# A change to a kernel

A Trainium2 kernel in raw Bass. Each change is traced through the code before it is run; then its result is given, and at the end why.

## The inputs

The reference program's inputs, by name, type and shape:

~~~text
x: float32 [8, 100, 256]
ctx_1024: float32 [8, 361, 256]
L0_xattn_Wq: float32 [256, 256]
L0_xattn_bq: float32 [256]
L0_xattn_Wk: float32 [256, 256]
L0_xattn_bk: float32 [256]
L0_xattn_Wv: float32 [256, 256]
L0_xattn_bv: float32 [256]
L0_xattn_Wp: float32 [256, 256]
L0_xattn_bp: float32 [256]
L0_ffn_ln_gamma: float32 [256]
L0_ffn_ln_beta: float32 [256]
L0_ffn_router_w: float32 [8, 256]
L0_ffn_gate_up_w: float32 [8, 1536, 256]
L0_ffn_down_w: float32 [8, 256, 768]
L0_ffn_shared_gate_up_w: float32 [512, 256]
L0_ffn_shared_down_w: float32 [256, 256]
L1_xattn_W: float32 [256, 256]
L1_xattn_b: float32 [256]
L1_ffn_router_w: float32 [8, 256]
L1_ffn_w1: float32 [8, 256, 1024]
L1_ffn_b1: float32 [8, 1024]
L1_ffn_w2: float32 [8, 1024, 256]
L1_ffn_b2: float32 [8, 256]
~~~

## The kernel

This version passes the check below. Parts that the changes do not touch are left out, as marked.

~~~python
import math
from collections import namedtuple
from contextlib import ExitStack
import numpy as np
import concourse.bass as bass
from concourse import mybir
NB, TOK, C = 8, 100, 256
KEYS = 361
HEADS = 16
HD = C // HEADS
KC = 2
P = 128
NE = 8
# ... lines 14 to 21 left out
TOPK = 2
TILES = (TOPK * NB * TOK + NE * (P - 1)) // P
SLOTS = TILES * P
# ... lines 25 to 36 left out
CONST = [("ident", P), ("headmask", KC * KV), ("earlier", P), ("ones", P), ("expert_m", NB * NE),
         ("tile_edge", NE * (TILES // 2)), ("tile_no", TILES), ("cap_base", NB * NE), ("spare_row", NB), ("minus_half", 1), ("eps", 1),
# ... lines 39 to 45 left out
def constants():
# ... lines 47 to 56 left out
    c["tile_edge"][:] = np.tile(P * np.arange(TILES // 2), NE)
    c["tile_no"][:] = np.arange(TILES)
# ... lines 59 to 63 left out
def after(eng, sem, n):
    if isinstance(n, int) and n <= 0:
        return
    eng.wait_ge(sem, n)
# ... lines 68 to 71 left out
Beat = namedtuple("Beat", "n half pair")
# ... lines 73 to 78 left out
kv_done kvm_ready q_transposed qT_ready attn_done den_recip attn_scaled q_plus_bv o_ready o_transposed oT_ready
proj_done x_plus_bp x1_ready
mv1 rstd1 n1_ready mv2 rstd2 n2_ready scaled_by_gamma nrm_ready nrm_kept nrm_transposed nrmT_ready
# ... lines 82 to 85 left out
xg_even xg_odd xg_transposed xgT_ready gu_done silu_done h_ready h_transposed hT_lo hT_hi down_done y_copied y_even y_odd
# ... lines 87 to 89 left out
av_done x3_ready st4 mv4 ve4 rstd4 xn4_made xn4_ready xn4_transposed xn4T_ready
r_logitsT_done r_logitsT_copied r_logits_done r_centred r_exponentials r_hots r_rank_done
r_pick r_slots_ready r_scattered
w1_even w1_odd w2_even w2_odd xe_even xe_odd xe_transposed xeT_ready up1_done gelu_done down1_done yT_ready yT_transposed
y1_copied y1_even y1_odd z_even z_odd out_ready out_stored
""".split()
Sems = namedtuple("Sems", SEMS)
def two_layers(nc, x_d, ctx_d, proj_w_d, bias_d, rows_d, routers_d, shared_w_d, experts_d, wx_d, bx_d,
# ... lines 98 to 102 left out
    with ctx:
# ... lines 104 to 202 left out
        over_edge = sb("over_edge", NE * (TILES // 2))
# ... lines 204 to 208 left out
        tile_cmp = sb("tile_cmp", TILES * NE, rows=1)
        tile_expert = sb("tile_expert", TILES, rows=1)
        tile_off = sb("tile_off", TILES, i32, rows=1)
        slots0 = sb("slots0", TOPK * NB, u32, rows=TOK)
        slots1 = sb("slots1", 2 * NB, u32, rows=TOK)
        psum = ctx.enter_context(nc.psum_tensor("psum", [P, 8 * BANK], f32))
        def bank(n, cols=BANK, rows=P, at=0):
# ... lines 216 to 227 left out
        def _(sp):
# ... lines 229 to 250 left out
            after(sp, s.proj_done, NB)
            after(sp, s.nrm_ready, NB)
# ... lines 253 to 260 left out
            with sp.Fori(0, TILES // 2 - 1, 1) as j:
# ... lines 262 to 265 left out
            after(sp, s.down_done, TILES)
# ... lines 267 to 297 left out
            for n in range(NB):
                after(sp, s.out_ready, n + 1)
                sp.dma_start(out_d[n, :, :], row(x_sb, n)).then_inc(s.out_stored, 16)
            sp.wait_ge(s.out_stored, 16 * NB)
        @block.gpsimd
        def _(pool):
            def tt(out, a, b, op):
                return nc.gpsimd.tensor_tensor(out, a, b, op)
            after(pool, s.consts_in, 16)
            zeros = const("zero")
            pool.dma_start(xg_dram.rearrange("(p s) c -> p s c", p=P),
                           zeros.unsqueeze(1).to_broadcast([P, SLOTS // P, C])).then_inc(s.zeroed, 16)
            pool.dma_start(xe_dram[0:NE * CAP, :].rearrange("(p s) c -> p s c", p=NE * CAP // 10),
                           zeros[0:NE * CAP // 10, :].unsqueeze(1).to_broadcast([NE * CAP // 10, 10, C])).then_inc(s.zeroed, 16)
            def inverse_deviation(kind, b, mv_sem, ve_sem, rstd_sem):
                after(pool, mv_sem, b.n + 1)
                tt(ve[kind][:, :], mv[kind][:, 1:2], const("eps", TOK), ALU.add).then_inc(ve_sem, 1)
                pool.wait_ge(ve_sem, b.n + 1)
                tt(rstd[kind][:, :], ve[kind][:, :], const("minus_half", TOK), ALU.pow).then_inc(rstd_sem, 1)
            def beat_a(a, b, c, nxt):
# ... lines 318 to 324 stand in the diff
                    after(pool, s.kq_max, a.n + 1)
                    tt(split(kq, 4 * HEADS), split(kq, 4 * HEADS), each(kq_m[:, :], HD), ALU.subtract).then_inc(s.kq_centered, 1)
                if c:
# ... lines 328 to 335 stand in the diff
                    nc.gpsimd.tensor_copy(row(rows_sb, c.n), nrm).then_inc(s.nrm_kept, 1)
                if a:
                    after(pool, s.kq_recip, a.n + 1)
                    after(pool, s.q_transposed, a.n)
                    after(pool, s.q_plus_bv, a.n)
                    tt(split(q_sb, HEADS), split(kqe[0:TOK, 3 * C:4 * C], HEADS),
                       each(kq_r[0:TOK, 3 * HEADS:4 * HEADS], HD), ALU.mult).then_inc(s.q_ready, 1)
                    after(pool, s.o_ready, a.n)
                    pool.wait_ge(s.q_ready, a.n + 1)
                    tt(q_bv, q_sb, rows4[0:TOK, 0:C], ALU.add).then_inc(s.q_plus_bv, 1)
            inverse_deviation(0, beat(0, 0), s.mv0, s.ve0, s.rstd0)
            after(pool, s.attn_w_in, 48)
            beat_a(beat(0, 0), None, None, beat(0, 1))
            beat_a(beat(0, 1), beat(0, 0), None, beat(0, 2))
            with pool.Fori(0, NB // 2 - 2, 1) as j:
                for k in range(2):
                    beat_a(beat(j, k + 2), beat(j, k + 1), beat(j, k), beat(j, k + 3))
            for k in range(NB - 2, NB + 2):
                beat_a(beat(0, k) if k < NB else None, beat(0, k - 1) if k - 1 < NB else None, beat(0, k - 2),
                       beat(0, k + 1) if k + 1 < NB else None)
            pool.wait_ge(s.zeroed, 32)
            pool.wait_ge(s.nrm_kept, NB)
            pool.wait_ge(s.slots_ready, 2)
            for n in range(NB):
                for k in range(TOPK):
# ... lines 361 to 368 stand in the diff
                after(pool, s.x2_ready, n - 1)
                for k in range(TOPK):
                    nc.gpsimd.indirect_dma_start(
                        out=yg[b.half][:, k * C:(k + 1) * C], out_offset=None, in_=yg_dram,
                        in_offset=bass.IndirectOffsetOnAxis(ap=slots0[:, k * NB + n:k * NB + n + 1], axis=0)
                    ).then_inc((s.yg_even, s.yg_odd)[b.half], 16)
                inverse_deviation(3, b, s.mv3, s.ve3, s.rstd3)
                if n:
                    inverse_deviation(4, beat(0, n - 1), s.mv4, s.ve4, s.rstd4)
            inverse_deviation(4, beat(0, NB - 1), s.mv4, s.ve4, s.rstd4)
            pool.wait_ge(s.zeroed, 32)
            pool.wait_ge(s.xn4_ready, NB)
            pool.wait_ge(s.r_slots_ready, 2)
            for n in range(NB):
# ... lines 383 to 390 stand in the diff
                nc.gpsimd.indirect_dma_start(
                    out=z_sb[b.half], out_offset=None, in_=ye_dram,
                    in_offset=bass.IndirectOffsetOnAxis(ap=slots1[:, NB + n:NB + n + 1], axis=0)
                ).then_inc((s.z_even, s.z_odd)[b.half], 16)
        @block.scalar
# ... lines 396 to 401 stand in the diff
                    after(act, s.kq_done, a.n)
# ... lines 403 to 409 stand in the diff
                    after(act, s.vr_ready, a.n)
                    copy(v_sb, bank(2, KCH * C, KR)).then_inc(s.v_copied, 1)
                    after(act, s.kq_centered, a.n + 1)
                    after(act, s.kv_done, a.n)
                    after(act, s.q_ready, a.n)
                    after(act, s.kq_sum, a.n)
                    nc.scalar.activation(kqe, kq, ACT.Exp).then_inc(s.kq_exp, 1)
                if b:
                    after(act, s.q_transposed, b.n + 1)
                    after(act, s.attn_done, b.n)
                    copy(qT, bank(5, KC * TOK)).then_inc(s.qT_ready, 1)
                if c:
                    after(act, s.nrm_transposed, c.n + 1)
                    copy(split(rowsT[:, :], KC)[:, :, ds(c.n * TOK, TOK)], split(bank(4, KC * TOK), KC)).then_inc(s.nrmT_ready, 1)
            beat_a(beat(0, 0), None, None)
            beat_a(beat(0, 1), beat(0, 0), None)
            with act.Fori(0, NB // 2 - 1, 1) as j:
                for k in range(2):
                    beat_a(beat(j, k + 2), beat(j, k + 1), beat(j, k))
            beat_a(None, beat(0, NB - 1), beat(0, NB - 2))
# ... lines 430 to 433 left out
            act.wait_ge(s.centred, 1)
            nc.scalar.activation(be["exp"][:, :], be["cent"][:, :], ACT.Exp).then_inc(s.exponentials, 1)
            act.wait_ge(s.gap, 1)
            nc.scalar.activation(tb["egap"][:, :], tb["gap"][:, :], ACT.Exp).then_inc(s.gap_exp, 1)
            act.wait_ge(s.nrm_kept, NB)
            for m, h in enumerate(SHARED_ORDER):
                for g in range(KC):
                    after(act, s.sh_up_done, KC * m + g + 1)
                    after(act, s.sh_hid, KC * (m - 1) + g + 1)
                    nc.scalar.activation(sh_sg[:, g * HT:(g + 1) * HT], bank(4 * h + 2 * g, HT), ACT.Silu).then_inc(s.sh_silu, 1)
            def tile(i, last):
                for j3 in range(3):
                    after(act, s.gu_done, 3 * i.n + j3 + 1)
                    after(act, s.h_ready, 3 * i.n + j3 - 2)
                    nc.scalar.activation(sg[:, j3 * C:(j3 + 1) * C], bank(j3, C), ACT.Silu).then_inc(s.silu_done, 1)
                if last:
                    result(last)
                after(act, s.h_transposed, 2 * i.n + 2)
                after(act, s.down_done, i.n)
                copy(hT[:, FF0 // 2:], bank(4, FF0 // 2)).then_inc(s.hT_hi, 1)
# ... lines 454 to 460 stand in the diff
            tile(beat(0, 0), None)
            with act.Fori(0, TILES // 2 - 1, 1) as j:
                for k in range(1, 3):
                    tile(beat(j, k), beat(j, k - 1))
            tile(beat(0, TILES - 1), beat(0, TILES - 2))
            result(beat(0, TILES - 1))
            act.wait_ge(s.wx_in, 32)
            def beat_c(a, b, c):
                if b:
                    after(act, s.xn3_transposed, b.n + 1)
                    after(act, s.q1_done, b.n)
                    copy(xn3T, bank(4, KC * TOK)).then_inc(s.xn3T_ready, 1)
                    after(act, s.q1_done, b.n + 1)
                    after(act, s.score_done, b.n)
                    for g in range(KC):
                        nc.scalar.activation(q1T[:, g * TOK:(g + 1) * TOK], bank(5, TOK, at=g * TOK), ACT.Identity,
                                             bias=bx[:, g:g + 1]).then_inc(s.q1T_ready, 1)
                if a:
                    after(act, s.kT_done, a.n + 1)
                    after(act, s.score_done, a.n - 1)
# ... lines 481 to 494 left out
                if c:
                    after(act, s.xn4_transposed, c.n + 1)
                    copy(split(rowsT[:, :], KC)[:, :, ds(c.n * TOK, TOK)], split(bank(4, KC * TOK), KC)).then_inc(s.xn4T_ready, 1)
            beat_c(beat(0, 0), None, None)
            beat_c(beat(0, 1), beat(0, 0), None)
            with act.Fori(0, NB // 2 - 1, 1) as j:
                for k in range(2):
                    beat_c(beat(j, k + 2), beat(j, k + 1), beat(j, k))
            beat_c(None, beat(0, NB - 1), beat(0, NB - 2))
            beat_c(None, None, beat(0, NB - 1))
            for h in range(2):
                after(act, s.r_logitsT_done, h + 1)
                copy(logitsT[:, h * HT:(h + 1) * HT], bank(h, HT, NE)).then_inc(s.r_logitsT_copied, 1)
            act.wait_ge(s.r_centred, 1)
            nc.scalar.activation(be["exp"][:, :], be["cent"][:, :], ACT.Exp).then_inc(s.r_exponentials, 1)
            act.wait_ge(s.small_in, 16 * 4)
            def expert(e, last):
                for j8 in range(FC1):
                    after(act, s.up1_done, FC1 * e.n + j8 + 1)
                    after(act, s.down1_done, e.n)
                    nc.scalar.activation(hidT[:, j8 * CAP:(j8 + 1) * CAP], bank(j8 % 3, CAP), ACT.Gelu,
                                         bias=b1[:, ds(e.n * FC1 + j8, 1)]).then_inc(s.gelu_done, 1)
                if last:
                    result1(last)
# ... lines 519 to 525 stand in the diff
                              split(y1[e.half], 2)).then_inc(stored, 16)
            expert(beat(0, 0), None)
            with act.Fori(0, NE // 2 - 1, 1) as j:
                for k in range(1, 3):
                    expert(beat(j, k), beat(j, k - 1))
            expert(beat(0, NE - 1), beat(0, NE - 2))
            result1(beat(0, NE - 1))
        @block.vector
        def _(dve):
            def tt(out, a, b, op):
                return nc.vector.tensor_tensor(out, a, b, op)
            def reduce(out, in_, op):
                return nc.vector.tensor_reduce(out, in_, AX.X, op)
            def moments(kind, b, src, st_sem, mv_sem):
                nc.vector.bn_stats(bn[kind][:, :], src).then_inc(st_sem, 1)
                after_alone(dve, st_sem, b.n + 1)
                nc.vector.bn_aggr(mv[kind][:, :], bn[kind][:, :]).then_inc(mv_sem, 1)
            def normalise(kind, b, out, src, mv_sem, rstd_sem):
                dve.wait_ge(mv_sem, b.n + 1)
                after(dve, rstd_sem, b.n + 1)
                return nc.vector.tensor_scalar(out, src, mv[kind][:, 0:1], rstd[kind][:, :], ALU.subtract, ALU.mult)
            def first_norm_moments(b):
                moments(0, b, row(x_sb, b.n), s.st0, s.mv0)
            def first_norm(b):
                after(dve, s.xn_transposed, b.n)
                normalise(0, b, xn, row(x_sb, b.n), s.mv0, s.rstd0).then_inc(s.xn_ready, 1)
            for t in ctxT:
                nc.vector.memset(split(t, KC)[:, :, KEYS:KCH * KR], 0.0).then_inc(s.zero_pad, 1)
            nc.vector.memset(split(xnT, KC)[:, :, TOK:KR], 0.0).then_inc(s.zero_pad, 1)
            nc.vector.memset(hots[:, NB * NE:], 0.0).then_inc(s.zero_pad, 1)
            nc.vector.memset(zero8[:, :], 0.0).then_inc(s.zero_pad, 1)
            after(dve, s.x_in, 16)
            first_norm_moments(beat(0, 0))
            first_norm(beat(0, 0))
            after(dve, s.attn_w_in, 48)
            after(dve, s.consts_in, 16)
            def beat_a(a, b, c, nxt):
                if c:
                    after(dve, s.attn_done, c.n + 1)
                    num = split(bank(7, KC * KV, TOK), KC)
                    nc.vector.reciprocal(split(den[:, :], KC), num[:, :, P:KV]).then_inc(s.den_recip, 1)
                    dve.wait_ge(s.den_recip, c.n + 1)
# ... lines 568 to 574 stand in the diff
                if nxt:
                    first_norm_moments(nxt)
                if a:
                    after(dve, s.kq_done, a.n + 1)
                    after(dve, s.kq_exp, a.n)
                    tt(kq, bank(0, 4 * C, KR), bias4[0:KR, :], ALU.add).then_inc(s.kq_biased, 1)
                if nxt:
                    first_norm(nxt)
                if a:
                    dve.wait_ge(s.kq_biased, a.n + 1)
                    reduce(kq_m[:, :], split(kq, 4 * HEADS), ALU.max).then_inc(s.kq_max, 1)
                if c:
                    after(dve, s.proj_done, c.n + 1)
                    after(dve, s.x_plus_bp, c.n + 1)
                    tt(row(x_sb, c.n), bank(6, C, TOK), xbp, ALU.add).then_inc(s.x1_ready, 1)
                    after_alone(dve, s.x1_ready, c.n + 1)
                    moments(1, c, row(x_sb, c.n), s.st1, s.mv1)
                    normalise(1, c, n1, row(x_sb, c.n), s.mv1, s.rstd1).then_inc(s.n1_ready, 1)
                    dve.wait_ge(s.n1_ready, c.n + 1)
                    moments(2, c, n1, s.st2, s.mv2)
                if b:
                    after(dve, s.kv_done, b.n + 1)
# ... lines 597 to 603 stand in the diff
                    reduce(kq_s[:, :], split(kqe, 4 * HEADS), ALU.add).then_inc(s.kq_sum, 1)
                    dve.wait_ge(s.kq_sum, a.n + 1)
                    after(dve, s.q_ready, a.n)
                    nc.vector.reciprocal(kq_r[:, :], kq_s[:, :]).then_inc(s.kq_recip, 1)
                    dve.wait_ge(s.kq_recip, a.n + 1)
                    after(dve, s.v_copied, a.n + 1)
                    after(dve, s.kv_done, a.n)
                    vr_v = vr.rearrange("p (c g n) -> p c g n", c=KCH, g=KC)
                    for g in range(KC):
                        per_head = split(kq_r[:, 0:KCH * HEADS], KCH)[:, :, g * HG:(g + 1) * HG]
                        tt(vr_v[:, :, g, 0:P].rearrange("p c (h d) -> p c h d", h=HG),
                           split(v_sb, KCH)[:, :, g * P:(g + 1) * P].rearrange("p c (h d) -> p c h d", h=HG),
                           per_head.unsqueeze(3).to_broadcast([KR, KCH, HG, HD]), ALU.mult)
                        last = nc.vector.tensor_copy(vr_v[:, :, g, P:KV], per_head)
                    last.then_inc(s.vr_ready, 1)
            beat_a(beat(0, 0), None, None, beat(0, 1))
            beat_a(beat(0, 1), beat(0, 0), None, beat(0, 2))
            with dve.Fori(0, NB // 2 - 2, 1) as j:
                for k in range(2):
                    beat_a(beat(j, k + 2), beat(j, k + 1), beat(j, k), beat(j, k + 3))
# ... lines 624 to 662 left out
            then(tt(split(over_edge[:, :], NE), each(rank[:, NB * NE:], TILES // 2), split(const("tile_edge"), NE), ALU.is_gt))
# ... lines 664 to 673 left out
            then(tt(split(tile_cmp[:, :], TILES), each(const("tile_no", 1), NE),
                    tiles_scan[0:1, :].unsqueeze(1).to_broadcast([1, TILES, NE]), ALU.is_ge))
            then(reduce(tile_expert[:, :], split(tile_cmp[:, :], TILES), ALU.add))
# ... lines 677 to 701 left out
            with dve.Fori(0, TILES // 2 - 1, 1) as j:
                for k in range(1, 3):
                    tile(beat(j, k), beat(j, k + 1))
            tile(beat(0, TILES - 1), None)
            def beat_c(a, b, c, nxt):
# ... lines 707 to 711 left out
                if nxt:
                    gathered = (s.yg_even, s.yg_odd)[nxt.half]
                    after(dve, gathered, 32 * (nxt.pair + 1))
# ... lines 715 to 750 left out
            beat_c(None, beat(0, NB - 1), beat(0, NB - 2), None)
            probabilities(s.r_logits_done, s.r_centred, s.r_exponentials)
            first_largest("probs", "top1", "hot1")
            nc.vector.tensor_copy(hots[:, 0:NB * NE], be["hot1"][:, :]).then_inc(s.r_hots, 1)
            then(tt(be["pick2"][:, :], be["hot1"][:, :], const("cap_base", TOK), ALU.mult))
            then(reduce(tb["base"][:, :], by_token("pick2"), ALU.add))
            after(dve, s.r_rank_done, 1)
            tt(be["pick1"][:, :], be["hot1"][:, :], bank(3, NB * NE, TOK), ALU.mult).then_inc(s.r_pick, 1)
            dve.wait_ge(s.r_pick, 1)
            then(reduce(tb["pos"][:, :], by_token("pick1"), ALU.add))
            then(nc.vector.tensor_scalar(tb["kept"][:, :], tb["pos"][:, :], float(CAP), None, ALU.is_lt))
            then(tt(tb["raw"][:, :], tb["base"][:, :], tb["pos"][:, :], ALU.add))
            then(tt(tb["rel"][:, :], tb["raw"][:, :], const("spare_row", TOK), ALU.subtract))
            then(tt(tb["relk"][:, :], tb["rel"][:, :], tb["kept"][:, :], ALU.mult))
            tt(slots1[:, 0:NB], tb["relk"][:, :], const("spare_row", TOK), ALU.add).then_inc(s.r_slots_ready, 1)
            nc.vector.scalar_tensor_tensor(slots1[:, NB:], tb["pos"][:, :], float(CAP - 1), tb["base"][:, :],
                                           ALU.min, ALU.add).then_inc(s.r_slots_ready, 1)
            then(tt(tb["w"][:, :], tb["top1"][:, :], tb["kept"][:, :], ALU.mult))
            def next_rows1(e):
                after(dve, s.xe_transposed, e.n + 1)
                after(dve, s.up1_done, FC1 * e.n)
# ... lines 772 to 778 stand in the diff
            dve.wait_ge(s.small_in, 16 * 4)
            next_rows1(beat(0, 0))
            with dve.Fori(0, NE - 1, 1) as j:
                e, nxt = Beat(j, 0, 0), Beat(j + 1, 0, 0)
                next_rows1(nxt)
                down1(e)
            down1(beat(0, NE - 1))
            for n in range(NB):
                b = beat(0, n)
                after(dve, (s.z_even, s.z_odd)[b.half], 16 * (b.pair + 1))
                nc.vector.scalar_tensor_tensor(row(x_sb, n), z_sb[b.half], tb["w"][:, n:n + 1], row(x_sb, n),
                                               ALU.mult, ALU.add).then_inc(s.out_ready, 1)
        @block.tensor
        def _(pe):
            mm, tr = nc.tensor.matmul, nc.tensor.transpose
            after(pe, s.consts_in, 16)
            def weight(n, k):
                return proj_w[:, (n * KC + k) * C:(n * KC + k + 1) * C]
            def keys(half, k, c):
                return split(ctxT[half], KC)[:, k, c * KR:(c + 1) * KR]
            def transpose_rows(bank_no, src, rows=TOK):
                for g in range(KC):
                    last = tr(bank(bank_no, rows, at=g * rows), src[:, g * P:(g + 1) * P], ident[0:rows, 0:rows])
                return last
            pe.wait_ge(s.zero_pad, 5)
# ... lines 804 to 810 stand in the diff
                    after(pe, s.kq_biased, a.n)
                    for c3 in range(KCH):
                        for k in range(KC):
                            mm(bank(0, C, KR, at=c3 * C), keys(a.half, k, c3), weight(1, k), start=k == 0, stop=k == KC - 1)
                    after(pe, s.xnT_ready, a.n + 1)
                    for k in range(KC):
                        last = mm(bank(0, C, KR, at=KCH * C), xnT[:, k * KR:(k + 1) * KR], weight(0, k), start=k == 0, stop=k == KC - 1)
                    last.then_inc(s.kq_done, 1)
                if c:
                    after(pe, s.o_ready, c.n + 1)
                    after(pe, s.qT_ready, c.n + 1)
                    transpose_rows(5, o_sb).then_inc(s.o_transposed, 1)
                if a:
                    after(pe, s.v_copied, a.n)
                    for c3 in range(KCH):
                        for k in range(KC):
                            last = mm(bank(2, C, KR, at=c3 * C), keys(a.half, k, c3), weight(2, k), start=k == 0, stop=k == KC - 1)
                        if c3 == 0 and c:
                            project(c)
                    last.then_inc(s.v_done, 1)
                elif c:
                    project(c)
                if b:
                    after(pe, s.vr_ready, b.n + 1)
                    after(pe, s.x1_ready, b.n)
                    for g in range(KC):
                        for c3 in range(KCH):
                            rows = KR if c3 < KCH - 1 else KLAST
                            last = mm(bank(6, KV, at=g * KV), kqe[0:rows, c3 * C + g * P:c3 * C + (g + 1) * P],
                                      vr[0:rows, (c3 * KC + g) * KV:(c3 * KC + g + 1) * KV], start=c3 == 0, stop=c3 == KCH - 1)
                    last.then_inc(s.kv_done, 1)
                    after(pe, s.q_ready, b.n + 1)
                    after(pe, s.oT_ready, b.n)
                    transpose_rows(5, q_sb).then_inc(s.q_transposed, 1)
                    after(pe, s.kvm_ready, b.n + 1)
                    after(pe, s.qT_ready, b.n + 1)
                    after(pe, s.attn_scaled, KC * b.n)
                    for g in range(KC):
                        last = mm(bank(7, KV, TOK, at=g * KV), qT[:, g * TOK:(g + 1) * TOK], kvm[:, g * KV:(g + 1) * KV], start=True, stop=True)
                    last.then_inc(s.attn_done, 1)
# ... lines 851 to 857 stand in the diff
                after(pe, s.kvm_ready, c.n + 1)
                for k in range(KC):
                    last = mm(bank(6, C, TOK), oT[:, k * TOK:(k + 1) * TOK], weight(3, k), start=k == 0, stop=k == KC - 1)
                last.then_inc(s.proj_done, 1)
            beat_a(beat(0, 0), None, None)
            beat_a(beat(0, 1), beat(0, 0), None)
            with pe.Fori(0, NB // 2 - 1, 1) as j:
                for k in range(2):
                    beat_a(beat(j, k + 2), beat(j, k + 1), beat(j, k))
            beat_a(None, beat(0, NB - 1), beat(0, NB - 2))
            beat_a(None, None, beat(0, NB - 1))
            def route(which, logitsT_done, logitsT_copied, logits_done):
                for h in range(2):
                    for k in range(KC):
                        last = mm(bank(h, HT, NE), routers[:, (which * KC + k) * NE:(which * KC + k + 1) * NE],
                                  rowsT[:, k * NT + h * HT:k * NT + (h + 1) * HT], start=k == 0, stop=k == KC - 1)
                    last.then_inc(logitsT_done, 1)
                after(pe, logitsT_copied, 2)
                for n in range(NB):
                    last = tr(bank(2, NE, TOK, at=n * NE), logitsT[:, n * TOK:(n + 1) * TOK], ident[0:NE, 0:NE])
                last.then_inc(logits_done, 1)
            def ranks(done):
                for n in range(NB):
                    mm(bank(3, (NB - n) * NE, at=(n + 1) * NE), const("ones", TOK),
                       hots[:, n * NE:(n + 1) * NE].unsqueeze(1).to_broadcast([TOK, NB - n, NE]),
# ... lines 883 to 889 stand in the diff
                for g in range(KC):
                    for part in range(2):
                        o = bank(4 * h + 2 * g + part, HT)
                        for k in range(KC):
                            at = k * 2 * FFS + part * FFS + g * P
                            last = mm(o, shared_w[:, at:at + P], rowsT[:, k * NT + h * HT:k * NT + (h + 1) * HT], start=k == 0, stop=k == KC - 1)
                    last.then_inc(s.sh_up_done, 1)
            shared_up(SHARED_ORDER[0])
            after(pe, s.both_hot, 1)
            ranks(s.rank_done)
            after(pe, s.rank_copied, 1)
            shared_up(SHARED_ORDER[1])
            for n in range(NB):
                after(pe, s.sh_hid, 2 * KC)
                after(pe, s.x1s_ready, n - 3)
                for k in range(KC):
                    last = mm(bank(n % 4, C, TOK), sh_hT[:, k * NT + n * TOK:k * NT + (n + 1) * TOK],
                              shared_w[:, KC * 2 * FFS + k * C:KC * 2 * FFS + (k + 1) * C], start=k == 0, stop=k == KC - 1)
                last.then_inc(s.sh_down_done, 1)
            def rows_in(i):
                after(pe, (s.xg_even, s.xg_odd)[i.half], 16 * (i.pair + 1))
                after(pe, s.xgT_ready, i.n)
                transpose_rows(6, xg[i.half], P).then_inc(s.xg_transposed, 1)
            def gate_up(i):
                off = pe.value_load(tile_off[0:1, ds(i.n, 1)], min_val=0, max_val=(NE - 1) * EW)
                after(pe, s.xgT_ready, i.n + 1)
                for j3 in range(3):
                    after(pe, s.h_ready, 3 * i.n + j3 - 2)
                    for k in range(KC):
                        last = mm(bank(j3), xgT[:, k * P:(k + 1) * P], wres[:, ds(off + (k * GU + j3 * BANK), BANK)], start=k == 0, stop=k == KC - 1)
                    last.then_inc(s.gu_done, 1)
                return off
            def down(i):
# ... lines 923 to 929 stand in the diff
            def transpose_hidden(i):
                for half in range(2):
                    after(pe, (s.hT_lo, s.hT_hi)[half], i.n)
                    for m in range(FC0 // 2):
                        k = half * (FC0 // 2) + m
                        after(pe, s.h_ready, 3 * i.n + k // 2 + 1)
                        last = tr(bank(3 + half, P, at=m * P), h_sb[:, k * P:(k + 1) * P], ident)
                    last.then_inc(s.h_transposed, 1)
            after(pe, s.tile_off, 1)
            after(pe, s.experts_in, 16 * NE)
            after(pe, s.x1s_ready, NB)
            rows_in(beat(0, 0))
            gate_up(beat(0, 0))
            transpose_hidden(beat(0, 0))
            rows_in(beat(0, 1))
            with pe.Fori(0, TILES // 2 - 1, 1) as j:
                for k in range(1, 3):
                    gate_up(beat(j, k))
                    down(beat(j, k - 1))
                    transpose_hidden(beat(j, k))
                    rows_in(beat(j, k + 1))
            gate_up(beat(0, TILES - 1))
            down(beat(0, TILES - 2))
            transpose_hidden(beat(0, TILES - 1))
            down(beat(0, TILES - 1))
            after(pe, s.wx_in, 32)
# ... lines 956 to 962 stand in the diff
                    after(pe, s.kT_ready, KC * a.n)
                    for g in range(KC):
                        for k in range(KC):
                            last = mm(bank(g, KEYS), wx[:, k * C + g * P:k * C + (g + 1) * P], ctxT2[a.half][:, k * KEYS:(k + 1) * KEYS],
                                      start=k == 0, stop=k == KC - 1)
                    last.then_inc(s.kT_done, 1)
                if b:
                    after(pe, s.xn3T_ready, b.n + 1)
                    after(pe, s.pT_ready, b.n)
                    for g in range(KC):
                        for k in range(KC):
                            last = mm(bank(5, TOK, at=g * TOK), wx[:, k * C + g * P:k * C + (g + 1) * P], xn3T[:, k * TOK:(k + 1) * TOK],
                                      start=k == 0, stop=k == KC - 1)
                    last.then_inc(s.q1_done, 1)
# ... lines 977 to 983 stand in the diff
                    after(pe, s.p_ready, b.n)
                    for k in range(KC):
                        last = mm(bank(6, KEYS, TOK), q1T[:, k * TOK:(k + 1) * TOK], kT[b.half][:, k * KEYS:(k + 1) * KEYS],
                                  start=k == 0, stop=k == KC - 1)
                    last.then_inc(s.score_done, 1)
                if a:
                    after(pe, s.kT_ready, KC * (a.n + 1))
                    after(pe, s.vn_ready, a.n)
                    for c3 in range(KCH):
                        rows = KR if c3 < KCH - 1 else KLAST
                        for g in range(KC):
                            last = tr(bank(2, P, rows, at=c3 * C + g * P), kT[a.half][:, g * KEYS + c3 * KR:g * KEYS + c3 * KR + rows], ident)
                    last.then_inc(s.vT_done, 1)
                if b:
                    after(pe, s.p_ready, b.n + 1)
                    for c3 in range(KCH):
                        rows = KR if c3 < KCH - 1 else KLAST
                        last = tr(bank(5, TOK, rows, at=c3 * TOK), p_sb[:, c3 * KR:c3 * KR + rows], ident[0:TOK, 0:TOK])
                    last.then_inc(s.p_transposed, 1)
                    after(pe, s.pT_ready, b.n + 1)
                    after(pe, s.x3_ready, b.n)
                    for c3 in range(KCH):
                        rows = KR if c3 < KCH - 1 else KLAST
                        last = mm(bank(7, C, TOK), pT[0:rows, c3 * TOK:(c3 + 1) * TOK], v_nat[0:rows, c3 * C:(c3 + 1) * C],
                                  start=c3 == 0, stop=c3 == KCH - 1)
                    last.then_inc(s.av_done, 1)
            beat_c(beat(0, 0), None, None)
            beat_c(beat(0, 1), beat(0, 0), None)
            with pe.Fori(0, NB // 2 - 1, 1) as j:
                for k in range(2):
# ... lines 1014 to 1020 stand in the diff
            after(pe, s.r_pick, 1)
            def rows_in1(e):
                after(pe, (s.xe_even, s.xe_odd)[e.half], 16 * (e.pair + 1))
                after(pe, s.xeT_ready, e.n)
                for k in range(KC):
                    for m in range(2):
                        last = tr(bank(5, HALF, at=k * CAP + m * HALF), xe[e.half][:, m * C + k * P:m * C + (k + 1) * P], ident[0:HALF, 0:HALF])
# ... lines 1028 to 1034 stand in the diff
                last.then_inc(s.yT_transposed, 1)
            def expert(e, last_e, nxt):
                after(pe, (s.w1_even, s.w1_odd)[e.half], 16 * (e.pair + 1))
                after(pe, s.xeT_ready, e.n + 1)
                for j8 in range(FC1):
                    after(pe, s.gelu_done, FC1 * e.n + j8 - 2)
                    for k in range(KC):
                        last = mm(bank(j8 % 3, CAP), w1[e.half][:, k * FF1 + j8 * P:k * FF1 + (j8 + 1) * P], xeT[:, k * CAP:(k + 1) * CAP],
                                  start=k == 0, stop=k == KC - 1)
                    last.then_inc(s.up1_done, 1)
                if last_e:
                    rows_out1(last_e)
                if nxt:
                    rows_in1(nxt)
                after(pe, (s.w2_even, s.w2_odd)[e.half], 16 * (e.pair + 1))
                after(pe, s.yT_ready, KC * e.n)
                for j8 in range(FC1):
                    after(pe, s.gelu_done, FC1 * e.n + j8 + 1)
                    for g in range(KC):
                        last = mm(bank(3 + g, CAP), w2[e.half][:, j8 * C + g * P:j8 * C + (g + 1) * P], hidT[:, j8 * CAP:(j8 + 1) * CAP],
                                  start=j8 == 0, stop=j8 == FC1 - 1)
                last.then_inc(s.down1_done, 1)
            rows_in1(beat(0, 0))
            expert(beat(0, 0), None, beat(0, 1))
            with pe.Fori(0, NE // 2 - 1, 1) as j:
# ... lines 1060 to 1065 stand in the diff
    return w.reshape(k // P, P, n).transpose(1, 0, 2).reshape(P, -1)
def kernel(**inputs):
    import numpy as _np
    import concourse.bacc as _bacc
    from concourse import mybir as _mybir
    from concourse.bass_utils import run_bass_kernel_spmd as _run
    a = {k: _np.asarray(v) for k, v in inputs.items()}
    gu = a["L0_ffn_gate_up_w"].transpose(0, 2, 1).reshape(NE, KC, P, 2, 3, C).transpose(0, 2, 1, 4, 3, 5).reshape(NE, P, KC * GU)
    dn = a["L0_ffn_down_w"].transpose(0, 2, 1).reshape(NE, FC0, P, C).transpose(0, 2, 1, 3).reshape(NE, P, FC0 * C)
    wide = lambda rows: _np.tile(_np.concatenate([a[n] for n in rows])[None, :], (P, 1))
    arrays = {
        "x": a["x"].transpose(1, 0, 2).reshape(TOK, NB * C),
        "ctx": a["ctx_1024"].transpose(0, 2, 1).reshape(NB, KC, P, KEYS).transpose(0, 2, 1, 3).reshape(NB, P, KC * KEYS),
        "proj_w": _np.concatenate([_chunks(a[n].T) for n in ("L0_xattn_Wq", "L0_xattn_Wk", "L0_xattn_Wv", "L0_xattn_Wp")], axis=1),
        "bias": wide(["L0_xattn_bk"] * KCH + ["L0_xattn_bq"]),
        "rows": wide(["L0_xattn_bv", "L0_xattn_bp", "L0_ffn_ln_gamma", "L0_ffn_ln_beta"]),
        "routers": _np.concatenate([_chunks(a["L0_ffn_router_w"].T), _chunks(a["L1_ffn_router_w"].T)], axis=1),
        "shared_w": _np.concatenate([_chunks(a["L0_ffn_shared_gate_up_w"].T), _chunks(a["L0_ffn_shared_down_w"].T)], axis=1),
        "experts": _np.concatenate([gu, dn], axis=2),
        "wx": _chunks(a["L1_xattn_W"].T),
        "bx": a["L1_xattn_b"].reshape(KC, P).T,
# ... lines 1087 to 1099 left out
~~~

## The check

Each version is built for the chip and then run in the instruction-level simulator with its race detector on. The run must end, and the outputs must be finite and agree with the reference within bounds. A version can fail by a data race, a semaphore race, a deadlock, NaN or inf, wrong values, a read of memory that it has not written, or a refusal by the build. The simulator fills memory that was never written with NaN and refuses most reads of bytes that still belong to an earlier tile.

## Change 1, to the kernel above

~~~diff
--- before.py
+++ after.py
@@ -318,7 +318,6 @@
                 if nxt:
                     inverse_deviation(0, nxt, s.mv0, s.ve0, s.rstd0)
                 if c:
-                    after(pool, s.x1_ready, c.n)
                     tt(xbp, row(x_sb, c.n), rows4[0:TOK, C:2 * C], ALU.add).then_inc(s.x_plus_bp, 1)
                     inverse_deviation(1, c, s.mv1, s.ve1, s.rstd1)
                 if a:
@@ -328,8 +327,8 @@
                     inverse_deviation(2, c, s.mv2, s.ve2, s.rstd2)
                     after(pool, s.n2_ready, c.n + 1)
                     tt(n2, n2, rows4[0:TOK, 2 * C:3 * C], ALU.mult).then_inc(s.scaled_by_gamma, 1)
-                    after(pool, s.nrm_transposed, c.n)
-                    after(pool, s.nrm_kept, c.n)
+                    if not a:
+                        after(pool, s.nrm_transposed, c.n)
                     pool.wait_ge(s.scaled_by_gamma, c.n + 1)
                     tt(nrm, n2, rows4[0:TOK, 3 * C:4 * C], ALU.add).then_inc(s.nrm_ready, 1)
                     pool.wait_ge(s.nrm_ready, c.n + 1)
@@ -361,8 +360,8 @@
                     nc.gpsimd.indirect_dma_start(
                         out=xg_dram, out_offset=bass.IndirectOffsetOnAxis(ap=slots0[:, k * NB + n:k * NB + n + 1], axis=0),
                         in_=rows_sb[:, n * C:(n + 1) * C], in_offset=None).then_inc(s.scattered, 16)
-            after(pool, s.y_even, 16 * (TILES // 2))
-            after(pool, s.y_odd, 16 * (TILES // 2))
+            after(pool, s.y_even, 16 * (TILES // 2 + 1))
+            after(pool, s.y_odd, 16 * (TILES // 2 + 1))
             after(pool, s.down_done, TILES)
             for n in range(NB):
                 b = beat(0, n)
@@ -383,8 +382,8 @@
                 nc.gpsimd.indirect_dma_start(
                     out=xe_dram, out_offset=bass.IndirectOffsetOnAxis(ap=slots1[:, n:n + 1], axis=0),
                     in_=rows_sb[:, n * C:(n + 1) * C], in_offset=None).then_inc(s.r_scattered, 16)
-            after(pool, s.y1_even, 16 * (NE // 2))
-            after(pool, s.y1_odd, 16 * (NE // 2))
+            after(pool, s.y1_even, 16 * (NE // 2 + 1))
+            after(pool, s.y1_odd, 16 * (NE // 2 + 1))
             for n in range(NB):
                 b = beat(0, n)
                 after(pool, s.out_ready, n - 1)
@@ -396,6 +395,10 @@
         def _(act):
             def copy(out, in_):
                 return nc.scalar.copy(out, in_)
+            for counted in (s.nrmT_ready, s.xn4T_ready):
+                act.sem_inc(counted, 1)
+            for counted in (s.y_even, s.y_odd, s.y1_even, s.y1_odd):
+                act.sem_inc(counted, 16)
             def beat_a(a, b, c):
                 if a:
                     after(act, s.xn_transposed, a.n + 1)
@@ -403,7 +406,6 @@
                     copy(split(xnT, KC)[:, :, 0:TOK], split(bank(4, KC * TOK), KC)).then_inc(s.xnT_ready, 1)
                 if c:
                     after(act, s.o_transposed, c.n + 1)
-                    after(act, s.proj_done, c.n)
                     copy(oT, bank(5, KC * TOK)).then_inc(s.oT_ready, 1)
                 if a:
                     after(act, s.v_done, a.n + 1)
@@ -454,7 +456,7 @@
             def result(i):
                 stored = (s.y_even, s.y_odd)[i.half]
                 after(act, s.down_done, i.n + 1)
-                after(act, stored, 16 * i.pair)
+                after(act, stored, 16 * (i.pair + 1))
                 copy(y_sb[i.half], bank(5, C)).then_inc(s.y_copied, 1)
                 act.wait_ge(s.y_copied, i.n + 1)
                 act.dma_start(yg_dram[ds(i.n * P, P), :], y_sb[i.half]).then_inc(stored, 16)
@@ -519,7 +521,7 @@
             def result1(e):
                 stored = (s.y1_even, s.y1_odd)[e.half]
                 after(act, s.yT_transposed, e.n + 1)
-                after(act, stored, 16 * e.pair)
+                after(act, stored, 16 * (e.pair + 1))
                 copy(y1[e.half], bank(6, 2 * C, HALF)).then_inc(s.y1_copied, 1)
                 act.wait_ge(s.y1_copied, e.n + 1)
                 act.dma_start(ye_dram[ds(e.n * CAP, CAP), :].rearrange("(m p) c -> p m c", p=HALF),
@@ -568,7 +570,6 @@
                     for g in range(KC):
                         tt(split(o1[:, g * P:(g + 1) * P], HG), split(num[:, g, 0:P], HG),
                            each(den[:, g * HG:(g + 1) * HG], HD), ALU.mult).then_inc(s.attn_scaled, 1)
-                    after(dve, s.o_transposed, c.n)
                     after(dve, s.q_plus_bv, c.n + 1)
                     dve.wait_ge(s.attn_scaled, KC * (c.n + 1))
                     tt(o_sb, o1, q_bv, ALU.add).then_inc(s.o_ready, 1)
@@ -597,7 +598,6 @@
                     after(dve, s.attn_done, b.n)
                     tt(kvm, bank(6, KC * KV), const("headmask"), ALU.mult).then_inc(s.kvm_ready, 1)
                 if c:
-                    after(dve, s.nrm_ready, c.n)
                     normalise(2, c, n2, n1, s.mv2, s.rstd2).then_inc(s.n2_ready, 1)
                 if a:
                     after(dve, s.kq_exp, a.n + 1)
@@ -772,7 +772,6 @@
                 nc.vector.tensor_copy(xeT, bank(5, KC * CAP)).then_inc(s.xeT_ready, 1)
             def down1(e):
                 after(dve, s.down1_done, e.n + 1)
-                after(dve, s.yT_transposed, e.n)
                 for g in range(KC):
                     nc.vector.tensor_scalar(yT[:, g * CAP:(g + 1) * CAP], bank(3 + g, CAP), b2[:, ds(e.n * KC + g, 1)], None,
                                             ALU.add).then_inc(s.yT_ready, 1)
@@ -804,7 +803,7 @@
             def beat_a(a, b, c):
                 if a:
                     after(pe, s.xn_ready, a.n + 1)
-                    after(pe, s.nrmT_ready, a.n - 2)
+                    after(pe, s.nrmT_ready, a.n - 1)
                     transpose_rows(4, xn).then_inc(s.xn_transposed, 1)
                     after(pe, ctx_half(a), 16 * (a.pair + 1))
                     after(pe, s.attn_w_in, 48)
@@ -851,7 +850,7 @@
                 if c:
                     after(pe, s.nrm_ready, c.n + 1)
                     after(pe, s.xnT_ready, min(c.n + 3, NB) if isinstance(c.n, int) else c.n + 3)
-                    after(pe, s.nrmT_ready, c.n)
+                    after(pe, s.nrmT_ready, c.n + 1)
                     transpose_rows(4, nrm).then_inc(s.nrm_transposed, 1)
             def project(c):
                 after(pe, s.oT_ready, c.n + 1)
@@ -883,7 +882,7 @@
                        start=n == 0, stop=False, skip_group_check=True)
                 last = mm(bank(3, (NB + 1) * NE), const("earlier", TOK), hots[:, :], start=False, stop=True, skip_group_check=True)
                 last.then_inc(done, 1)
-            after(pe, s.nrmT_ready, NB)
+            after(pe, s.nrmT_ready, NB + 1)
             after(pe, s.small_in, 16 * 4)
             route(0, s.logitsT_done, s.logitsT_copied, s.logits_done)
             def shared_up(h):
@@ -923,7 +922,6 @@
                 off = pe.value_load(tile_off[0:1, ds(i.n, 1)], min_val=0, max_val=(NE - 1) * EW)
                 after(pe, s.hT_lo, i.n + 1)
                 after(pe, s.hT_hi, i.n + 1)
-                after(pe, s.y_copied, i.n)
                 for k in range(FC0):
                     last = mm(bank(5, C), hT[:, k * P:(k + 1) * P], wres[:, ds(off + (KC * GU + k * C), C)], start=k == 0, stop=k == FC0 - 1)
                 last.then_inc(s.down_done, 1)
@@ -956,7 +954,7 @@
             def beat_c(a, b, c):
                 if b:
                     after(pe, s.xn3_ready, b.n + 1)
-                    after(pe, s.xn4T_ready, b.n - 1)
+                    after(pe, s.xn4T_ready, b.n)
                     transpose_rows(4, xn3).then_inc(s.xn3_transposed, 1)
                 if a:
                     after(pe, (s.ctx2_even, s.ctx2_odd)[a.half], 16 * (a.pair + 1))
@@ -977,7 +975,7 @@
                 if c:
                     after(pe, s.xn4_made, c.n + 1)
                     after(pe, s.xn3T_ready, min(c.n + 2, NB) if isinstance(c.n, int) else c.n + 2)
-                    after(pe, s.xn4T_ready, c.n)
+                    after(pe, s.xn4T_ready, c.n + 1)
                     transpose_rows(4, xn4).then_inc(s.xn4_transposed, 1)
                 if b:
                     after(pe, s.q1T_ready, KC * (b.n + 1))
@@ -1014,7 +1012,7 @@
                     beat_c(beat(j, k + 2), beat(j, k + 1), beat(j, k))
             beat_c(None, beat(0, NB - 1), beat(0, NB - 2))
             beat_c(None, None, beat(0, NB - 1))
-            after(pe, s.xn4T_ready, NB)
+            after(pe, s.xn4T_ready, NB + 1)
             route(1, s.r_logitsT_done, s.r_logitsT_copied, s.r_logits_done)
             after(pe, s.r_hots, 1)
             ranks(s.r_rank_done)
@@ -1028,7 +1026,6 @@
                 last.then_inc(s.xe_transposed, 1)
             def rows_out1(e):
                 after(pe, s.yT_ready, KC * (e.n + 1))
-                after(pe, s.y1_copied, e.n)
                 for m in range(2):
                     for g in range(KC):
                         last = tr(bank(6, P, HALF, at=m * C + g * P), yT[:, g * CAP + m * HALF:g * CAP + (m + 1) * HALF], ident)
@@ -1060,6 +1057,7 @@
                 for k in range(1, 3):
                     expert(beat(j, k), beat(j, k - 1), beat(j, k + 1))
             expert(beat(0, NE - 1), beat(0, NE - 2), None)
+            after(pe, s.y1_copied, NE - 1)
             rows_out1(beat(0, NE - 1))
 def _chunks(w):
     k, n = w.shape
~~~

### Trace

1. Hunks in order.
 - Pool `beat_a`: `x1_ready` wait before `xbp` removed.
 - Pool: `nrm_transposed` wait kept only when `a` is absent; `nrm_kept` wait removed (buffer `nrm`).
 - Pool: `y_even`/`y_odd` and `y1_even`/`y1_odd` totals raised by 16.
 - Act: `sem_inc` by 1 on `nrmT_ready`, `xn4T_ready`; by 16 on the four store semaphores.
 - Act: `proj_done` wait before `oT` removed; `result` and `result1` thresholds raised by 16.
 - DVE: `o_transposed` (`o_sb`), `nrm_ready` (`n2`) and `yT_transposed` (`yT`) waits removed.
 - PE: `nrmT_ready` and `xn4T_ready` thresholds raised by 1; `y_copied` (bank 5) and `y1_copied` (bank 6) waits removed, one `y1_copied` wait added before the last `rows_out1`.

2. `xbp`: can pool overwrite it for c while DVE still reads it for c-1? One beat earlier pool ran `inverse_deviation(1, c, ...)` for c-1, which waits `mv1` >= c. On DVE, `tt(row(x_sb, c.n), bank(6...), xbp, ...)` is issued ahead of `moments(1, c, ...)`. The Trainium skill states that VectorE is a strict FIFO, so the `bn_aggr` that raises `mv1` to c follows that read. For c=1 pool has seen `mv1` >= 1. Closed.

3. `nrm` against PE's transpose of c-1, with `a` present: a.n = c.n+2. Pool earlier in the beat waits `kq_max` >= a.n+1. DVE raises it after `kq_done` a.n+1; PE raises that after `after(pe, s.nrmT_ready, a.n - 1)`. At c=1, a=3: threshold 2, one credit plus the copy of c=0, and that copy followed `nrm_transposed` 1. At c=0, a=2: threshold 1, the credit, and nothing to protect. At c=5, a=7: threshold 6, copies 0 to 4. With `a` absent (c=6, 7) the explicit wait remains. Closed.

4. `nrm` against pool's own `tensor_copy` to `rows_sb`: is the removed `nrm_kept` wait needed? `pool.wait_ge(s.scaled_by_gamma, c.n + 1)` stands just before the `nrm` write. That increment comes from a pool multiply issued after the copy for c-1. The skill warns that consecutive Pool instructions are no barrier between cores, but an instruction completes only when all eight cores are done, and each core takes the queue in order. Completion of the later multiply therefore covers the earlier copy; both use the same token partitions. Closed.

5. Credits on `nrmT_ready`: Act is the printed incrementer, and its `sem_inc` stands ahead of every copy in the stream. PE thresholds: `a.n - 1` was `a.n - 2`; `c.n + 1` was `c.n`; `NB + 1` = 9 for 8 copies. Each is the old one plus one. At a=0, 1 the thresholds are -1 and 0 and skip; at a=2 the credit meets 1. At c=0 it is 1, where the old wait was skipped. `xn4T_ready`: `b.n`, `c.n + 1`, 9, likewise. b=0 skips; b=1 needs 1, the credit; b=7 needs 7, copies 0 to 5. Could a copy stand in for the credit? It only comes later in the same stream, so no threshold is met early. Closed on the printed users; left-out lines are not judged.

6. Store semaphores: TILES = (1600 + 1016) // 128 = 20, so each parity has 10 stores. Act credits 16, waits 16*(pair+1), copies, stores with +16. Pair 0: 16, met by the credit. Pair 1: 32, credit plus one whole store. Pair 9: 160. Pool's total is 16*11 = 176 = 16 + 160. For `y1`, 4 stores: 16*5 = 80 = 16 + 64. Only one store per semaphore is in flight, because Act waits for the previous full count first; partial counts cannot be misread. The skill's rule for a DMA semaphore is to dedicate one, at 0 at first DMA use. Here it stands at 16. Does that break a wait? Every printed threshold includes the credit, the credit precedes the store in Act's own stream, and counts stay multiples of 16. The arithmetic holds. Whether a builder check objects is not shown, so a residual risk stays.

7. `oT`: Act waits `o_transposed` >= c+1. PE issues `project(c-1)` in the previous beat, ahead of `transpose_rows(5, o_sb)` for c. The skill states that matmuls complete in program order, so the read of `oT` is over. Closed.

8. `o_sb`: DVE waits `attn_done` >= c+1. PE raises it in the beat where b=c, and there the `if c` transpose of o for c-1 is issued before the `if b` block. c=1: the transpose of o 0 precedes attention 1. Closed by PE order.

9. `n2`: DVE's `normalise(2, ...)` waits `rstd2` >= c+1. Pool computes that after its `nrm` add for c-1, whose completion pool itself waited on with `pool.wait_ge(s.nrm_ready, ...)` a beat earlier. Closed.

10. `yT`: DVE waits `down1_done` >= e+1. In PE's `expert(e, last_e, nxt)`, `rows_out1(last_e)` for e-1 comes before the down matmuls of e. e=1 and e=7 both follow this; e=0 has no earlier reader. Closed.

11. Bank 5: `down(i)` could overwrite y of i-1 while Act reads it. `down(i)` waits `hT_hi` >= i+1. Act's `tile(i, last)` calls `result(last)` with last = i-1 before the `hT_hi` copy, and `result` waits `y_copied` itself. i=1, i=10 and i=19 all pass `last` = i-1. Closed, with no bank conflict.

12. Bank 6: `rows_out1(e)` against Act's copy of y1 for e-1. Act issues `result1(e-1)` at the end of `expert(e)`, after the gelus of e, so `yT_ready` does not order it. But `rows_out1(e)` is called in PE's `expert(e+1)` after the up loop, whose last wait is `gelu_done` >= FC1*(e+1) + FC1 - 3. That asks for a gelu of expert e+1 when FC1 exceeds 3; the name `j8` and the `- 2` and `% 3` fit 8, though its definition is left out. Such a gelu follows `result1(e-1)` in Act's FIFO. For e=1: `gelu_done` >= 21 with FC1 = 8, past the 16 of experts 0 and 1, hence past copy 0. The last call, e=7, has no following up loop, and the added `after(pe, s.y1_copied, NE - 1)` waits for 7 copies, 0 to 6. Act makes copy 6 in `expert(7)`, which needs `yT_transposed` 7, raised earlier in PE's own stream. No cycle.

13. Deadlock: removed waits cannot create one; each raised threshold is matched by a credit that Act issues at once.

14. Weighing: every removed wait is implied by another printed wait plus engine order, and each credit is matched in all printed waits. The riskiest new access is PE's bank 6 transpose for e against Act's y1 copy, closed by the next expert's `gelu_done` wait and, for the last, by `after(pe, s.y1_copied, NE - 1)`. What remains is a check on a credited DMA semaphore, or an unprinted user of one. The forecast is a pass.

Verdict before the run: it passes the check (chance of passing: 77 in 100).

### Result

The version passed the check.

## Why change 1 passed

A near version failed with a data race:

~~~text
PsumBankConflict: PSUM bank conflict (core 0): PE WRITE(psum) and the earlier Activation READ(psum) both use PSUM bank 6, partitions 0-31, and nothing orders them: the earlier instruction is Activation instruction #328 and engine PE is only synchronized with Activation instructions through #327.
Prior Instruction I-1285 : ACT TensorCopy wait:S[y1_even]>=64 out=[dt.float32@wres_set+17785:[[36864, 75], [1, 512]]] in=[dt.float32@psum_set+3072:[[4096, 75], [1, 512]]]  update:S[y1_copied]++1
[cut]
~~~

From that version to this one:

~~~diff
--- before.py
+++ after.py
@@ -1058,4 +1058,5 @@
                     expert(beat(j, k), beat(j, k - 1), beat(j, k + 1))
             expert(beat(0, NE - 1), beat(0, NE - 2), None)
+            after(pe, s.y1_copied, NE - 1)
             rows_out1(beat(0, NE - 1))
 def _chunks(w):
~~~

The weakest place is the last `rows_out1`, which writes bank 6 with the transposes of expert 7 while Activation may still be copying expert 6's y1 out of that bank. For every earlier e, `rows_out1(e)` runs in PE's `expert` for e+1, after the up loop has waited `gelu_done` for a gelu of e+1. Activation issues that gelu after `result1` for e-1. The last call has no up loop behind it, and `yT_ready` does not depend on the copy. The added `after(pe, s.y1_copied, NE - 1)` waits for 7 copies, experts 0 to 6.

The near version lacks only that line. Its message names Activation #328, a copy with `wait:S[y1_even]>=64`. By `16 * (e.pair + 1)` that is pair 3, expert 6, reading bank 6 over 75 partitions. PE was synchronized through #327, likely expert 7's last gelu, which the down loop waits for. In the kernel before the change, `after(pe, s.y1_copied, e.n)` inside `rows_out1` held this.

The rule is the checker's in the message: two engines on one PSUM bank and the same partitions need an order. The Trainium skill's PSUM page agrees and calls an unordered overlap a hardware error.

The trace in hindsight. The forecast was right. Step 12 decided it: it found the one call without a following up loop and the added line that covers it, and the near version's message confirms both the bank and the copy of expert 6. No step's conclusion is false. One detail in step 5 is: at c=0 the old wait was not skipped, because that call stands inside the `Fori`, where `c.n` is not a Python int, so `after` issued a wait for 0, which is met at once; nothing rests on it. Recounted: 20 tiles, totals 176 and 80, threshold 21 for e=1 with FC1 = 8, and 7 copies at the end. Step 12 took FC1 as 8 from a guess, though any value above 3 suffices; step 5 left unseen users of the credited counters open. The pass settles step 6's doubt about a builder check on the credited store semaphores, and step 14's about an unprinted user, for this check only. The skill asks that a DMA semaphore be 0 at first DMA use; here it is 16, and a chip was not run.

To carry over. When a per-iteration PSUM wait is removed because a later loop's wait implies it, check the peeled last call separately: see whether that implying wait still runs before it, and which explicit wait replaces it.
